# A change to a kernel

A Trainium2 kernel in raw Bass. Each change is traced through the code before it is run; then its result is given, and at the end why.

## The inputs

The reference program's inputs, by name, type and shape:

~~~text
x: float32 [64, 128, 128]
adj: float32 [64, 128, 128]
L0_gnn_att_w: float32 [256]
L0_gnn_att_b: float32 []
L1_gnn_W1: float32 [256, 128]
L1_gnn_b1: float32 [128]
L1_gnn_W2: float32 [128, 128]
L1_gnn_b2: float32 [128]
L1_gnn_gamma: float32 [128]
L1_gnn_beta: float32 [128]
~~~

## The kernel

This version passes the check below. Parts that the changes do not touch are left out, as marked.

~~~python
from contextlib import ExitStack
import concourse.bass as bass
from concourse import mybir
NB = 64
N = 128
D = 128
GB = 4
NG = NB // GB
W = GB * N
CH = 4
T = CH * 128
TILES = GB + 1
# ... lines 13 to 20 left out
ROW_STEPS, COL_STEPS, DENSE_ROW_STEPS = 28, 14, 8
# ... lines 22 to 31 left out
GROUP_STEPS = """loaded adj_loaded adjt_loaded xt_loaded xm2 lr sqx x2 x2m lpn pn pcl at1 at2 xcol lrc rowsb rowst_ps rowst d2 bj_ps
lg bjs esig esigc lse den nm denc lnn lnd ls lsc uu ucl l1 l2 qe q2e w0 dl w1 wt mm sw xmp sqm sws uqm lun un zz ez
ga tx hh bns bna vare lv rs x1s x1a x1t_ps x1t scan degs dega off offc mid rank vt bsq bdiff bad
held bc bm rbm rpn xmr mmr run th dec rd newton
fin1 fin2 fin3 fbns fbna fvare flv frs fout stored rows frows cols""".split()
# ... lines 37 to 39 left out
def two_graph_layers(nc, x_n, x_t, adj_n, adj_t, att_w, att_b, W1, b1, W2, b2, gamma, beta,
                     c_f32, c_fp16, c_sel, out, groups=NG):
    with ExitStack() as ctx:
        def sb(name, shape, dt=F32):
            return ctx.enter_context(nc.sbuf_tensor(name, shape, dt))
        sem = {n: ctx.enter_context(nc.semaphore(f"s_{n}"))
                                 for n in GROUP_STEPS + ["e_" + b for b in BATCH_STEPS] + ONCE_STEPS
                                 + ["dense_" + d for d in DENSE_STEPS]
                                 }
# ... lines 49 to 89 left out
        sqx, bjs, esig, lse, den, nm, lnn, lnd, ls, uw, ucl, l1, l2, qe, q2e, w0, dl, w1, wt = (
            sb(n, [128, W]) for n in "sqx bjs esig lse den nm lnn lnd ls uw ucl l1 l2 qe q2e w0 dl w1 wt".split())
# ... lines 92 to 107 left out
        lrs = sb("lrs", [128, 2 * GB])
        sws = sb("sws", [128, 2 * GB])
# ... lines 110 to 113 left out
        offc = sb("offc", [128, GB])
# ... lines 115 to 140 left out
        g_x1, g_x1t, g_hi, g_hj = xts[:, 0:128], xts[:, 128:256], xts[:, 256:384], xts[:, 384:512]
        g_h, g_z, g_sq, g_o = xm2[:, 0:128], xm2[:, 128:256], xm2[:, 256:384], xm2[:, 384:512]
        g_adj, g_adjt, g_rows, g_out = adjs[:, 0:128], adjt[:, 0:128], sqx[:, 0:128], fo[:, 0:128]
        g_ss, g_lv, g_r, g_w, g_deg, g_var, g_lv2, g_rs = (fbns[:, k:k + 1] for k in range(8))
        g_tiny = dict(vare=g_var, rs=g_rs, ra=fbns[:, 8:9], rb=fbns[:, 9:10], rsn=fbns[:, 10:11])
        g_bns, g_mv = bns[:, 0:6], mv[:, 0:2]
        banks = [ctx.enter_context(nc.psum_tensor(f"bank{k}", [128, 512], F32)) for k in range(8)]
        vg_ps, h_ps, y_ps = (b[:, :] for b in banks[0:3])
        o_ps, ie_ps, off_ps = banks[3][:, 0:128], banks[3][:, 128:128 + CH], banks[3][:, 136:136 + GB]
        lg_ps = banks[4][:, :]
        d2_ps = banks[5][:, :]
# ... lines 152 to 158 stand in the diff
            return t[:, bass.ds(b * width, width)]
        def cut(u):
            return slice(128 * u, 128 * (u + 1))
        def wide(a):
            return a.rearrange("p (b n) -> p b n", b=GB)
        def spread(col):
            return col.unsqueeze(2).to_broadcast([128, GB, 128])
        def settle(eng):
            eng.wait_ge(sem["ones"], 2)
        class Chain:
            def __init__(self, eng, sem_, steps):
# ... lines 170 to 186 left out
        def reuse(g, k):
            if first(g) and k < 3:
                return None
            return TILES * g + k - (5, 3, 3, 2, 2)[k] + 1
        def first(g):
            return isinstance(g, int) and g == 0
# ... lines 193 to 203 left out
        def _(sp):
# ... lines 205 to 224 left out
            def load_x(g):
                if not first(g):
                    sp.wait_ge(sem["d2"], g)
                    sp.wait_ge(sem["lr"], g)
# ... lines 229 to 253 left out
        def _(pool):
            tt = nc.gpsimd.tensor_tensor
            ones_c = ones_f[:, 0:GB]
            cols, rows = Chain(pool, sem["cols"], COL_STEPS), Chain(pool, sem["rows"], ROW_STEPS)
# ... lines 258 to 264 left out
            def rank_edges(g):
                settle(pool)
                pool.wait_ge(sem["scan"], g + 1)
                pool.wait_ge(sem["offc"], g + 1)
                if not first(g):
                    pool.wait_ge(sem["vt"], g)
                tt(wide(rank[:, :]), wide(scan[:, :]), spread(offc[:, :]), ALU.add).then_inc(sem["rank"], 1)
# ... lines 272 to 274 left out
            def weights(g):
# ... lines 276 to 291 left out
            def hold(g):
# ... lines 293 to 295 left out
                pool.wait_ge(sem["cols"], COL_STEPS * g + COL_STEPS)
# ... lines 297 to 300 left out
            def cols_1(g):
                cols.start(g)
# ... lines 303 to 308 left out
                cols(tt(vv[:, BB, :], c["bc"], ones_c, ALU.mult), wait=False)
                cols(tt(vv[:, X2, :], c["x2"], ones_c, ALU.mult), wait=False)
# ... lines 311 to 314 left out
                cols(tt(c["hbm"], c["bm"], half_c[:, :], ALU.mult))
                cols(tt(c["be"], c["hbm"], c["bc"], ALU.mult), wait=False)
            def cols_2(g):
                pool.wait_ge(sem["at1"], g + 1)
                pool.wait_ge(sem["at2"], g + 1)
                cols(tt(c["dat"], c["at1"], c["at2"], ALU.subtract))
                pool.wait_ge(sem["rpn"], g + 1)
                cols(tt(c["fac0"], c["dat"], c["rpn"], ALU.mult))
                cols(tt(c["fac"], c["fac0"], half_c[:, :], ALU.mult))
                pool.wait_ge(sem["lrc"], g + 1)
                cols(tt(vv[:, RR, :], lrs[:, 1:2 * GB:2], c["fac"], ALU.mult), wait=False)
                cols(tt(c["lcol"], lrs[:, 0:2 * GB:2], c["fac"], ALU.mult))
                cols(tt(vv[:, LL, :], c["lcol"], attb[:, :].to_broadcast([128, GB]), ALU.add))
            def split_rows(g):
# ... lines 329 to 331 left out
                cols(tt(rowsb[:, 0:ROWS], vals[:, :], ones_r, ALU.mult))
                cols(tt(q1[:, :], vals[:, :], rowsb[:, 0:ROWS], ALU.subtract))
                cols(tt(rowsb[:, ROWS:2 * ROWS], q1[:, :], ones_r, ALU.mult))
                cols(tt(q2[:, :], q1[:, :], rowsb[:, ROWS:2 * ROWS], ALU.subtract))
                tt(rowsb[:, 2 * ROWS:3 * ROWS], q2[:, :], ones_r, ALU.mult).then_inc(sem["rowsb"], 1)
                pool.wait_ge(sem["rowsb"], g + 1)
                cols.end()
            def rows_1(g):
                rows.start(g)
                pool.wait_ge(sem["held"], g + 1)
                pool.wait_ge(sem["sws"], g + 1)
                rows(tt(c["c1"], sws[:, 0:2 * GB:2], sws[:, 1:2 * GB:2], ALU.add))
# ... lines 344 to 392 left out
            def finish(g):
# ... lines 394 to 402 left out
                pool.wait_ge(sem["e_osb"], GB * g + GB)
# ... lines 404 to 408 left out
            def body(a, b, e, f):
                if b is not None:
                    hold(b)
                if a is not None:
                    cols_1(a)
                    cols_2(a)
                    split_rows(a)
                if b is not None:
                    rows_1(b)
                    rows_2(b)
                    rows_3(b)
                    rows_4(b)
                    h_part(b)
# ... lines 422 to 431 stand in the diff
        @block.scalar
        def _(act):
            fn = nc.scalar.activation
            nc.scalar.preload_act_table_set("natural_log_exp_and_others")
            act.wait_ge(sem["const"], 16 * 11)
            act.wait_ge(sem["ones"], 1)
            fn(selb[:, :], self_, ACT.Copy).then_inc(sem["selb"], 1)
            fn(identb[:, :], ident, ACT.Copy).then_inc(sem["selb"], 1)
            fn(colb[:, :], col_i1, ACT.Copy).then_inc(sem["selb"], 1)
            def l0_x(g):
                act.wait_ge(sem["xt_loaded"], 16 * g + 16)
                if not first(g):
                    act.wait_ge(sem["d2"], g)
                fn(xm2[:, :], xts[:, :], ACT.Copy, scale=-2.0).then_inc(sem["xm2"], 1)
                settle(act)
                act.wait_ge(sem["loaded"], 16 * g + 16)
# ... lines 448 to 458 stand in the diff
                act.wait_ge(sem["lpn"], g + 1)
                fn(c["pn"], c["lpn"], ACT.Exp, scale=0.5).then_inc(sem["pn"], 1)
            def l0_atanh(g):
                act.wait_ge(sem["pcl"], g + 1)
                fn(c["at1"], c["pcl"], ACT.Ln, bias=one1[:, :]).then_inc(sem["at1"], 1)
                fn(c["at2"], c["pcl"], ACT.Ln, bias=one1[:, :], scale=-1.0).then_inc(sem["at2"], 1)
            def l0_rows(g):
                act.wait_ge(sem["rowst_ps"], g + 1)
                if not first(g):
                    act.wait_ge(sem["d2"], g)
                    act.wait_ge(sem["bj_ps"], g)
                    act.wait_ge(sem["lg"], g)
                fn(rowst[:, :], rt_ps[0:PARTS * ROWS, :], ACT.Copy).then_inc(sem["rowst"], 1)
            def l0_bc(g):
                act.wait_ge(sem["bj_ps"], g + 1)
                if not first(g):
                    act.wait_ge(sem["den"], g)
                fn(bjs[:, :], bj_ps, ACT.Copy).then_inc(sem["bjs"], 1)
# ... lines 477 to 481 left out
            def l0_lse(g):
                act.wait_ge(sem["esigc"], g + 1)
                if not first(g):
                    act.wait_ge(sem["q2e"], g)
                fn(lse[:, :], esig[:, :], ACT.Ln, bias=one1[:, :]).then_inc(sem["lse"], 1)
            def l0_logs(g):
                act.wait_ge(sem["nm"], g + 1)
                fn(lnn[:, :], nm[:, :], ACT.Ln).then_inc(sem["lnn"], 1)
                act.wait_ge(sem["denc"], g + 1)
                fn(lnd[:, :], den[:, :], ACT.Ln).then_inc(sem["lnd"], 1)
# ... lines 492 to 500 left out
            def l0_w0(g):
                act.wait_ge(sem["q2e"], g + 1)
                if not first(g):
                    act.wait_ge(sem["wt"], g)
                fn(w0[:, :], q2e[:, :], ACT.Exp, scale=-1.0).then_inc(sem["w0"], 1)
            def l0_m(g):
                act.wait_ge(sem["sw"], g + 1)
                if not first(g):
                    act.wait_ge(sem["rows"], ROW_STEPS * g - ROW_STEPS + 1)
                fn(sws[:, :], sw_ps, ACT.Copy).then_inc(sem["sws"], 1)
                act.wait_ge(sem["xmp"], g + 1)
                if not first(g):
                    act.wait_ge(sem["mmr"], g)
                fn(sqm[:, :], m_ps, ACT.Square).then_inc(sem["sqm"], 1)
            def l0_un(g):
                act.wait_ge(sem["uqm"], g + 1)
                fn(c["lun"], c["uqm"], ACT.Ln).then_inc(sem["lun"], 1)
                act.wait_ge(sem["lun"], g + 1)
                fn(c["un"], c["lun"], ACT.Exp, scale=0.5).then_inc(sem["un"], 1)
            def l0_ez(g):
                act.wait_ge(sem["zz"], g + 1)
                fn(c["ez"], c["zz"], ACT.Exp, scale=2.0).then_inc(sem["ez"], 1)
# ... lines 523 to 527 left out
            def l0_x1t(g):
# ... lines 529 to 531 left out
                fn(x1t[:, :], lg_ps, ACT.Copy).then_inc(sem["x1t"], 1)
# ... lines 533 to 536 left out
            def split0(g, half):
                act.wait_ge(sem["e_tab"], 2 * g + half + 1)
                if not first(g):
                    act.wait_ge(sem["e_hps"], TILES * g)
                fn(tb[:, 2 * half:2 * half + 2, 0, :], tab_ps[half].rearrange("p (b k) -> p b k", b=2),
                   ACT.Copy).then_inc(sem["e_t0"], 1)
            def split1(g, half):
                act.wait_ge(sem["e_r1"], 2 * g + half + 1)
                fn(tb[:, 2 * half:2 * half + 2, 1, :], r1[:, half, :].rearrange("p (b k) -> p b k", b=2),
                   ACT.Copy).then_inc(sem["e_t1"], 1)
            def distance(g, k):
                q = TILES * g + k
# ... lines 549 to 560 left out
            def relu(g, k):
                q = TILES * g + k
                act.wait_ge(sem["e_hps"], q + 1)
                if not (first(g) and k == 0):
                    act.wait_ge(sem["e_yps"], q)
                fn(ht[:, :], h_ps, ACT.Relu, bias=b1c[:, :]).then_inc(sem["e_ht"], 1)
            def keep_y(g, k):
                q, s = TILES * g + k, slot(k)
                act.wait_ge(sem["e_yps"], q + 1)
                if reuse(g, k) is not None:
                    act.wait_ge(sem["e_ops"], GB * g if k == 0 else GB * g + k - 2)
                    act.wait_ge(sem["e_lnv"], reuse(g, k))
                fn(z[:, s, :], y_ps, ACT.Copy).then_inc(sem["e_z"], 1)
                if not (first(g) and k == 0):
                    act.wait_ge(sem["e_ss"], q)
                for n in range(CH):
                    last = fn(sq[:, cut(n)], y_ps[:, cut(n)], ACT.Square, accum_out=ss[:, s, n:n + 1])
                last.then_inc(sem["e_ss"], 1)
            def inv_std(g, k):
                q, s = TILES * g + k, slot(k)
                act.wait_ge(sem["e_ss"], q + 1)
                fn(lnv[:, s, :], ss[:, s, :], ACT.Ln, scale=1.0 / D, bias=eps1[:, :]).then_inc(sem["e_lnv"], 1)
                act.wait_ge(sem["e_lnv"], q + 1)
                if reuse(g, k) is not None:
                    act.wait_ge(sem["e_sit"], reuse(g, k))
                fn(rstd[:, s, :], lnv[:, s, :], ACT.Exp, scale=-0.5).then_inc(sem["e_rstd"], 1)
            def finish(g):
                act.wait_ge(sem["fvare"], g + 1)
                fn(f["lv"], f["vare"], ACT.Ln).then_inc(sem["flv"], 1)
                act.wait_ge(sem["flv"], g + 1)
                fn(f["rs"], f["lv"], ACT.Exp, scale=-0.5).then_inc(sem["frs"], 1)
            def store(g):
                act.wait_ge(sem["fout"], g + 1)
                act.dma_start(grp(out, g), fo[:, :]).then_inc(sem["stored"], 16)
# ... lines 595 to 673 stand in the diff
                with act.Fori(0, NB) as b:
                    act.wait_ge(sem["dense_loaded"], 32 * b + 32)
                    fn(g_x1, bt(x1_all, b), ACT.Copy).then_inc(sem["dense_x1"], 1)
                    act.wait_ge(sem["dense_x1t_ps"], b + 1)
                    fn(g_x1t, lg_ps[:, 0:128], ACT.Copy).then_inc(sem["dense_x1t"], 1)
                    act.wait_ge(sem["dense_hps"], b + 1)
                    fn(g_hi, h_ps[:, 0:128], ACT.Identity, bias=b1c[:, :]).then_inc(sem["dense_hidden_ready"], 1)
                    fn(g_hj, h_ps[:, 128:256], ACT.Copy).then_inc(sem["dense_hidden_ready"], 1)
                    with act.Fori(0, N) as i:
                        q = N * b + i
                        act.wait_ge(sem["dense_z"], q + 1)
# ... lines 685 to 691 left out
                        fn(g_o[:, bass.ds(i, 1)], o_ps[:, 0:1], ACT.Copy).then_inc(sem["dense_hidden_ready"], 1)
# ... lines 693 to 698 left out
        def _(dve):
            v = nc.vector
            tt, ts, stt = v.tensor_tensor, v.tensor_scalar, v.scalar_tensor_tensor
# ... lines 702 to 711 left out
            ts(w2s[:, :], w2s[:, :], -1.0 / D, None, ALU.mult).then_inc(sem["w2sum"], 1)
            dve.wait_ge(sem["b2c"], 1)
            ts(b2s[:, :], b2s[:, :], -1.0 / D, None, ALU.mult).then_inc(sem["b2c"], 1)
            dve.wait_ge(sem["w2sum"], 2)
            ts(w2c[:, :], w2[:, :], w2s[:, :], None, ALU.add).then_inc(sem["w2c"], 1)
            dve.wait_ge(sem["b2c"], 2)
            ts(b2c[:, :], b2b[:, :], b2s[:, :], None, ALU.add).then_inc(sem["b2c"], 1)
# ... lines 719 to 722 left out
            setup(ts(b2p[:, 0, :], b2c[:, :], 1.0, None, ALU.mult))
            setup(tt(b2r[:, :], b2c[:, :], b2p[:, 0, :], ALU.subtract))
            setup(ts(b2p[:, 1, :], b2r[:, :], 1.0, None, ALU.mult))
            setup(tt(b2p[:, 2, :], b2r[:, :], b2p[:, 1, :], ALU.subtract))
            setup(ts(b2k[:, :], b2p[:, 0, :], ident[:, 0:1], None, ALU.mult))
# ... lines 728 to 731 left out
            def x_sq(g):
                dve.wait_ge(sem["sqx"], g + 1)
                if not first(g):
                    dve.wait_ge(sem["held"], g)
                    dve.wait_ge(sem["cols"], COL_STEPS * g)
                v.tensor_reduce(c["x2"], wide(sqx[:, :]), AX_X, ALU.add).then_inc(sem["x2"], 1)
                dve.wait_ge(sem["x2"], g + 1)
                ts(c["x2m"], c["x2"], MIN_NORM, None, ALU.max).then_inc(sem["x2m"], 1)
                ts(c["bc"], c["x2"], -1.0, 1.0, ALU.mult, ALU.add).then_inc(sem["bc"], 1)
                dve.wait_ge(sem["bc"], g + 1)
                if not first(g):
                    dve.wait_ge(sem["rbm"], g)
                ts(c["bm"], c["bc"], MIN_NORM, None, ALU.max).then_inc(sem["bm"], 1)
            def reciprocals(g):
                dve.wait_ge(sem["bm"], g + 1)
                v.reciprocal(c["rbm"], c["bm"]).then_inc(sem["rbm"], 1)
# ... lines 748 to 753 stand in the diff
            def pairs_a(g):
                dve.wait_ge(sem["d2"], g + 1)
                if not first(g):
                    dve.wait_ge(sem["lnn"], g)
                    dve.wait_ge(sem["lnd"], g)
                ts(nm[:, :], d2_ps, TINY, None, ALU.max).then_inc(sem["nm"], 1)
                dve.wait_ge(sem["bjs"], g + 1)
                for u in range(GB):
                    last = stt(den[:, cut(u)], bjs[:, cut(u)], c["bc"][:, u:u + 1], d2_ps[:, cut(u)], ALU.mult, ALU.add)
                last.then_inc(sem["den"], 1)
                dve.wait_ge(sem["den"], g + 1)
                ts(den[:, :], den[:, :], MIN_NORM, None, ALU.max).then_inc(sem["denc"], 1)
            def pairs_b(g):
# ... lines 767 to 770 left out
                ts(ls[:, :], ls[:, :], LOG_MIN_NORM, None, ALU.max).then_inc(sem["lsc"], 1)
# ... lines 772 to 775 left out
            def clip_u(g):
# ... lines 777 to 780 left out
                ts(ucl[:, :], uw[:, :], CLIP, None, ALU.min).then_inc(sem["ucl"], 1)
            def dot_x(g):
                dve.wait_ge(sem["mm"], g + 1)
                tt(xmp[:, :], m_ps, grp(x_all, g), ALU.mult).then_inc(sem["xmp"], 1)
                dve.wait_ge(sem["xmp"], g + 1)
                if not first(g):
                    dve.wait_ge(sem["rows"], ROW_STEPS * g)
                v.tensor_reduce(c["xmr"], wide(xmp[:, :]), AX_X, ALU.add).then_inc(sem["xmr"], 1)
            def dot_m(g):
                dve.wait_ge(sem["sqm"], g + 1)
                v.tensor_reduce(c["mmr"], wide(sqm[:, :]), AX_X, ALU.add).then_inc(sem["mmr"], 1)
            def clip_uq(g):
                dve.wait_ge(sem["rows"], ROW_STEPS * g + UQ_STEP)
                ts(c["uqm"], c["uq"], MIN_NORM, None, ALU.max).then_inc(sem["uqm"], 1)
            def recip_un(g):
                dve.wait_ge(sem["un"], g + 1)
                v.reciprocal(c["run"], c["un"]).then_inc(sem["run"], 1)
            def tanh(g):
                dve.wait_ge(sem["ez"], g + 1)
                ts(c["e1"], c["ez"], 1.0, None, ALU.add).then_inc(sem["th"], 1)
                dve.wait_ge(sem["th"], 3 * g + 1)
                v.reciprocal(c["re"], c["e1"]).then_inc(sem["th"], 1)
                dve.wait_ge(sem["th"], 3 * g + 2)
                ts(c["th"], c["re"], -2.0, 1.0, ALU.mult, ALU.add).then_inc(sem["th"], 1)
            def recip_de(g):
                dve.wait_ge(sem["rows"], ROW_STEPS * g + DE_STEP)
                ts(c["dec"], c["de"], MIN_NORM, None, ALU.max).then_inc(sem["dec"], 1)
                dve.wait_ge(sem["dec"], g + 1)
                v.reciprocal(c["rd"], c["dec"]).then_inc(sem["rd"], 1)
# ... lines 810 to 814 left out
            def norm0_a(g):
# ... lines 816 to 830 left out
                ts(c["vare"], mv[:, 1:2 * GB:2], LN_EPS, None, ALU.add).then_inc(sem["vare"], 1)
            def norm0_b(g):
                rows.start(g)
                dve.wait_ge(sem["rs"], g + 1)
                newton(c, rows)
                if not first(g):
                    dve.wait_ge(sem["x1t_ps"], g)
                    dve.wait_ge(sem["x1a"], g)
                for u in range(GB):
                    last = ts(x1s[:, cut(u)], hh[:, cut(u)], mv[:, 2 * u:2 * u + 1], c["rsn"][:, u:u + 1],
                              ALU.subtract, ALU.mult)
                last.then_inc(sem["x1s"], 1)
            def ranks_a(g):
# ... lines 844 to 850 left out
                ts(c["dg"], scan[:, 127:W:128], 1.0, None, ALU.mult).then_inc(sem["degs"], 1)
                dve.wait_ge(sem["degs"], g + 1)
                ts(bt(deg_all, g, GB), c["dg"], 1.0, None, ALU.mult).then_inc(sem["dega"], 1)
                ts(bt(half_all, g, GB), c["dg"], 0.5, -0.5, ALU.mult, ALU.add).then_inc(sem["dega"], 1)
            def ranks_b(g):
                dve.wait_ge(sem["off"], g + 1)
                if not first(g):
                    dve.wait_ge(sem["rank"], g)
                    dve.wait_ge(sem["mid"], g)
                ts(offc[:, :], off_ps, 1.0, None, ALU.mult).then_inc(sem["offc"], 1)
                dve.wait_ge(sem["offc"], g + 1)
                dve.wait_ge(sem["dega"], 2 * g + 2)
                tt(bt(mid_all, g, GB), offc[:, :], bt(half_all, g, GB), ALU.add).then_inc(sem["mid"], 1)
            def split_r1(g, half):
                dve.wait_ge(sem["e_t0"], 2 * g + half + 1)
                if not first(g):
                    dve.wait_ge(sem["e_t1"], 2 * g)
                    dve.wait_ge(sem["e_t2b"], 2 * g)
                tt(r1[:, half, :].rearrange("p (b k) -> p b k", b=2), tab_ps[half].rearrange("p (b k) -> p b k", b=2),
                   tb[:, 2 * half:2 * half + 2, 0, :], ALU.subtract).then_inc(sem["e_r1"], 1)
# ... lines 871 to 874 left out
            def row_hot(g, k):
                q, s = TILES * g + k, slot(k)
                dve.wait_ge(sem["e_absd"], q + 1)
                if reuse(g, k) is not None:
                    dve.wait_ge(sem["e_hps"], reuse(g, k))
                    dve.wait_ge(sem["e_ie"], reuse(g, k))
                if k == 0:
                    for u in range(GB):
                        last = ts(si[:, s, cut(u)], absd[:, cut(u)], bt(half_all, GB * g + u, 1), None, ALU.is_le)
                else:
                    last = ts(si[:, s, :], absd[:, :], bt(half_all, GB * g + k - 1, 1), None, ALU.is_le)
                last.then_inc(sem["e_si"], 1)
            def col_hot(g, k):
                q, s = TILES * g + k, slot(k)
                dve.wait_ge(sem["e_vg"], q + 1)
                if reuse(g, k) is not None:
                    dve.wait_ge(sem["e_hps"], reuse(g, k))
                tt(sj[:, s, :], vg_ps, rank_tail if k == 0 else rank_main, ALU.is_equal).then_inc(sem["e_sj"], 1)
            def ie_copy(g, k):
                q, s = TILES * g + k, slot(k)
# ... lines 895 to 897 left out
                ts(ies[:, s, :], ie_ps, 1.0, None, ALU.mult).then_inc(sem["e_ies"], 1)
            def row_hot_t(g, k):
                q, s = TILES * g + k, slot(k)
                dve.wait_ge(sem["e_rstd"], q + 1)
                dve.wait_ge(sem["e_ies"], q + 1)
                if reuse(g, k) is not None:
                    dve.wait_ge(sem["e_ops"], GB * g if k == 0 else GB * g + k - 1 - (0, 2, 2, 2, 2)[k] + 1)
                for n in range(CH):
                    last = ts(sit[:, s, cut(n)], iota_i1, ies[:, s, n:n + 1], rstd[:, s, n:n + 1],
                              ALU.is_equal, ALU.mult)
                last.then_inc(sem["e_sit"], 1)
            def gamma_out(g, u):
                dve.wait_ge(sem["e_ops"], GB * g + u + 1)
                if not first(g):
                    dve.wait_ge(sem["fin2"], g)
                tt(osb[:, cut(u)], o_ps, gab[:, :], ALU.mult).then_inc(sem["e_osb"], 1)
            def finish_a(g):
# ... lines 915 to 923 left out
                dve.wait_ge(sem["fbna"], g + 1)
                ts(f["vare"], fmv[:, 1:2 * GB:2], LN_EPS, None, ALU.add).then_inc(sem["fvare"], 1)
            def finish_b(g):
                frows.start(g)
                dve.wait_ge(sem["frs"], g + 1)
                newton(f, frows)
                if not first(g):
                    dve.wait_ge(sem["stored"], 16 * g)
                for u in range(GB):
                    last = ts(fo[:, cut(u)], fin1[:, cut(u)], fmv[:, 2 * u:2 * u + 1], f["rsn"][:, u:u + 1],
# ... lines 934 to 1014 stand in the diff
            dve.wait_ge(sem["nall"], 2)
            ts(okn[:, 0:GB * groups], y_ps[:, 0:GB * groups], float(CAP), None, ALU.is_le).then_inc(sem["okn"], 1)
            ts(fl[:, 1:2], y_ps[:, 128:129], 0.0, None, ALU.is_le).then_inc(sem["okn"], 1)
            dve.wait_ge(sem["okn"], 2)
            v.tensor_reduce(fl[:, 2:3], okn[:, 0:GB * groups], AX_X, ALU.min).then_inc(sem["okn"], 1)
            dve.wait_ge(sem["okn"], 3)
            tt(fl[:, 3:4], fl[:, 1:2], fl[:, 2:3], ALU.mult).then_inc(sem["flagf"], 1)
            dve.wait_ge(sem["flagf"], 1)
            dve.wait_ge(sem["e_osb"], GB * groups)
            ts(flagi[:, :], fl[:, 3:4], -1.0, 1.0, ALU.mult, ALU.add).then_inc(sem["flag"], 1)
            def dense():
                drows = Chain(dve, sem["dense_rows"], DENSE_ROW_STEPS)
                with dve.Fori(0, NB) as b:
                    with dve.Fori(0, N) as i:
# ... lines 1029 to 1031 left out
                        ts(g_h, g_hj, g_hi[:, bass.ds(i, 1)], 0.0, ALU.add, ALU.max).then_inc(sem["dense_h"], 1)
# ... lines 1033 to 1048 left out
                    dve.wait_ge(sem["dense_rows"], drows.base + drows.k)
                    ts(g_var, g_mv[:, 1:2], LN_EPS, None, ALU.add).then_inc(sem["dense_var"], 1)
                    dve.wait_ge(sem["dense_rs"], b + 1)
                    newton(g_tiny, drows)
                    dve.wait_ge(sem["dense_stored"], 16 * b + 16)
                    ts(g_out, g_rows, g_mv[:, 0:1], g_tiny["rsn"], ALU.subtract, ALU.mult).then_inc(sem["dense_out"], 1)
            where_dense(dve, dense)
        @block.tensor
        def _(pe):
            mm = nc.tensor.matmul
            pe.wait_ge(sem["const"], 16 * 11)
# ... lines 1060 to 1075 stand in the diff
                for u in range(GB):
                    last = mm(bj_ps[:, cut(u)], selv[:, BB, u, :], rowst[:, :], start=True, stop=True)
                last.then_inc(sem["bj_ps"], 1)
                if not first(g):
                    pe.wait_ge(sem["esig"], g)
                if not (isinstance(g, int) and g < 2):
                    pe.wait_ge(sem["e_r1"], 2 * g - 2)
                for u in range(GB):
                    mm(lg_ps[:, cut(u)], rowst[:, :], selv[:, RR, u, :], start=True, stop=False)
                    last = mm(lg_ps[:, cut(u)], selv[:, LL, u, :], rowst[:, :], start=False, stop=True)
                last.then_inc(sem["lg"], 1)
            def gram(g):
                pe.wait_ge(sem["xm2"], g + 1)
                if not first(g):
                    pe.wait_ge(sem["nm"], g)
                    pe.wait_ge(sem["den"], g)
                for u in range(GB):
                    d2 = d2_ps[:, cut(u)]
                    mm(d2, xts[:, cut(u)], xm2[:, cut(u)], start=True, stop=False)
                    mm(d2, rowst[:, :], selv[:, X2, u, :], start=False, stop=False)
                    last = mm(d2, selv[:, X2, u, :], rowst[:, :], start=False, stop=True)
                last.then_inc(sem["d2"], 1)
            def with_x(g):
# ... lines 1099 to 1101 left out
                pe.wait_ge(sem["bjs"], g + 1)
                pe.wait_ge(sem["xcol"], g + 1)
                for u in range(GB):
                    last = mm(sw_ps[:, 2 * u:2 * u + 2], wt[:, cut(u)], onex2[:, 2 * u:2 * u + 2], start=True, stop=True)
                last.then_inc(sem["sw"], 1)
                for u in range(GB):
                    last = mm(m_ps[:, cut(u)], wt[:, cut(u)], bt(x_all, GB * g + u), start=True, stop=True)
                last.then_inc(sem["mm"], 1)
            def turn_x1(g, a):
                pe.wait_ge(sem["x1s"], g + 1)
                pe.wait_ge(sem["esig"], groups if a is None else a + 1)
                if not first(g):
                    pe.wait_ge(sem["e_r1"], 2 * g)
# ... lines 1115 to 1127 stand in the diff
                if half == 1:
                    pe.wait_ge(sem["hh"], g + 1)
                for u in range(2):
                    last = mm(tab_ps[half][:, 256 * u:256 * u + 256], x1t[:, cut(2 * half + u)], w1c[:, :], start=True, stop=True)
                last.then_inc(sem["e_tab"], 1)
            def row_ranks(g, k):
                q, s = TILES * g + k, slot(k)
                pe.wait_ge(sem["e_si"], q + 1)
                pe.wait_ge(sem["vt"], g + 1)
                if not (first(g) and k == 0):
                    pe.wait_ge(sem["e_sj"], q)
# ... lines 1139 to 1144 left out
            def row_numbers(g, k, a):
                q, s = TILES * g + k, slot(k)
                pe.wait_ge(sem["e_si"], q + 1)
                pe.wait_ge(sem["offc"], groups if a is None else a + 1)
                if not (first(g) and k == 0):
                    pe.wait_ge(sem["e_ies"], q)
                if k > 3:
                    pe.wait_ge(sem["e_osb"], GB * g + k - 3)
                elif not first(g):
                    pe.wait_ge(sem["e_osb"], GB * g)
# ... lines 1155 to 1157 left out
            def gather(g, k):
                q, s = TILES * g + k, slot(k)
# ... lines 1160 to 1170 left out
            def second(g, k):
                q = TILES * g + k
                pe.wait_ge(sem["e_ht"], q + 1)
                if not (first(g) and k == 0):
                    pe.wait_ge(sem["e_z"], q)
                    pe.wait_ge(sem["e_ss"], q)
                for n in range(CH):
                    mm(y_ps[:, cut(n)], onesb[:, :], b2k[0:PARTS, :], start=True, stop=False)
                    last = mm(y_ps[:, cut(n)], ht[:, cut(n)], w2c[:, :], start=False, stop=True)
                last.then_inc(sem["e_yps"], 1)
            def add_rows(g, k):
                q, s = TILES * g + k, slot(k)
                pe.wait_ge(sem["e_sit"], q + 1)
                pe.wait_ge(sem["e_z"], q + 1)
                pe.wait_ge(sem["e_ies"], TILES * g + min(k + 2, TILES - 1) + 1)
                if not (first(g) and k == 1):
                    pe.wait_ge(sem["e_osb"], GB * g + k - 1)
                mm(o_ps, sit[:, 0, cut(k - 1)], z[:, 0, cut(k - 1)], start=True, stop=False)
                for n in range(CH):
# ... lines 1190 to 1240 stand in the diff
                if b is not None:
                    row_ranks(b, 0)
                if e is not None:
                    add_rows(e, 4)
            run_groups(pe, body)
            pe.wait_ge(sem["dega"], 2 * groups)
            pe.wait_ge(sem["badr"], 1)
            mm(y_ps[:, 0:GB * groups], ones_f, deg_all[:, 0:GB * groups], start=True, stop=True).then_inc(sem["nall"], 1)
            mm(y_ps[:, 128:129], ones_f, fl[:, 0:1], start=True, stop=True).then_inc(sem["nall"], 1)
            def dense():
                with pe.Fori(0, NB) as b:
# ... lines 1252 to 1305 left out
~~~

## The check

Each version is built for the chip and then run in the instruction-level simulator with its race detector on. The run must end, and the outputs must be finite and agree with the reference within bounds. A version can fail by a data race, a semaphore race, a deadlock, NaN or inf, wrong values, a read of memory that it has not written, or a refusal by the build. The simulator fills memory that was never written with NaN and refuses most reads of bytes that still belong to an earlier tile.

## Change 1, to the kernel above

~~~diff
--- before.py
+++ after.py
@@ -152,7 +152,8 @@
         m_ps = banks[7][:, :]
         tab_ps = [banks[4][:, :], banks[7][:, :]]
         bj_ps = banks[6][:, :]
-        lr_ps, rt_ps, sw_ps = banks[6][:, 0:8], banks[6][:, 64:128].bitcast(BF16), banks[6][:, 128:136]
+        lr_ps = banks[3][:, 144:152]
+        rt_ps, sw_ps = banks[6][:, 64:128].bitcast(BF16), banks[6][:, 128:136]
         def grp(t, g, width=W):
             return t[:, bass.ds(g * width, width)]
         def bt(t, b, width=128):
@@ -422,10 +423,9 @@
                 if a is not None:
                     rank_edges(a)
                     badness(a)
+                    weights(a)
                 if b is not None:
                     keep_x1(b)
-                if a is not None:
-                    weights(a)
                 if e is not None:
                     finish(e)
             run_groups(pool, body)
@@ -448,11 +448,6 @@
                 if not first(g):
                     act.wait_ge(sem["x2"], g)
                 fn(sqx[:, :], grp(x_all, g), ACT.Square).then_inc(sem["sqx"], 1)
-            def l0_lr(g):
-                act.wait_ge(sem["lr"], g + 1)
-                if not first(g):
-                    act.wait_ge(sem["cols"], COL_STEPS * g)
-                fn(lrs[:, :], lr_ps, ACT.Copy).then_inc(sem["lrc"], 1)
             def l0_norm(g):
                 act.wait_ge(sem["x2m"], g + 1)
                 fn(c["lpn"], c["x2m"], ACT.Ln).then_inc(sem["lpn"], 1)
@@ -595,79 +590,80 @@
             def body(a, b, e, f):
                 if a is not None:
                     l0_x(a)
-                if b is not None:
-                    l0_m(b)
+                if e is not None:
+                    relu(e, 0)
                 if a is not None:
                     l0_norm(a)
-                    l0_lr(a)
-                if e is not None:
-                    relu(e, 0)
+                if e is not None:
+                    distance(e, 2)
                 if a is not None:
                     l0_atanh(a)
-                if e is not None:
-                    distance(e, 2)
-                if b is not None:
-                    l0_un(b)
                 if e is not None:
                     keep_y(e, 0)
                     inv_std(e, 0)
                 if b is not None:
-                    l0_ez(b)
+                    l0_m(b)
+                if e is not None:
+                    relu(e, 1)
                 if a is not None:
                     l0_rows(a)
                 if e is not None:
-                    relu(e, 1)
                     distance(e, 3)
-                if a is not None:
-                    l0_bc(a)
-                if e is not None:
                     keep_y(e, 1)
                     inv_std(e, 1)
+                if b is not None:
+                    l0_un(b)
+                if a is not None:
+                    l0_bc(a)
+                if e is not None:
+                    relu(e, 2)
+                if b is not None:
+                    l0_ez(b)
+                if e is not None:
+                    distance(e, 4)
                 if a is not None:
                     l0_esig(a)
+                if e is not None:
+                    keep_y(e, 2)
+                    inv_std(e, 2)
+                if a is not None:
+                    l0_lse(a)
                 if f is not None:
                     finish(f)
                 if e is not None:
-                    relu(e, 2)
-                    distance(e, 4)
+                    relu(e, 3)
+                if a is not None:
+                    l0_logs(a)
+                if e is not None:
+                    keep_y(e, 3)
+                    inv_std(e, 3)
                 if b is not None:
                     l0_rs(b)
-                if a is not None:
-                    l0_lse(a)
-                if e is not None:
-                    keep_y(e, 2)
-                    inv_std(e, 2)
-                if a is not None:
-                    l0_logs(a)
                 if f is not None:
                     store(f)
-                if e is not None:
-                    relu(e, 3)
                 if a is not None:
                     l0_u(a)
+                if e is not None:
+                    relu(e, 4)
                 if b is not None:
                     l0_x1t(b)
-                if e is not None:
-                    keep_y(e, 3)
-                    inv_std(e, 3)
                 if a is not None:
                     l0_at(a)
                 if e is not None:
-                    relu(e, 4)
+                    keep_y(e, 4)
+                    inv_std(e, 4)
                 if b is not None:
                     split0(b, 0)
                     distance(b, 0)
                     split1(b, 0)
-                if e is not None:
-                    keep_y(e, 4)
-                    inv_std(e, 4)
+                if a is not None:
+                    l0_w0(a)
                 if b is not None:
                     split0(b, 1)
                     distance(b, 1)
                     split1(b, 1)
                 if a is not None:
                     bad(a)
-                    l0_w0(a)
             run_groups(act, body)
             act.wait_ge(sem["stored"], 16 * groups)
             def dense():
@@ -748,6 +744,11 @@
                 dve.wait_ge(sem["pn"], g + 1)
                 ts(c["pcl"], c["pn"], CLIP, None, ALU.min).then_inc(sem["pcl"], 1)
                 v.reciprocal(c["rpn"], c["pn"]).then_inc(sem["rpn"], 1)
+            def keep_lr(g):
+                dve.wait_ge(sem["lr"], g + 1)
+                if not first(g):
+                    dve.wait_ge(sem["cols"], COL_STEPS * g)
+                ts(lrs[:, :], lr_ps, 1.0, None, ALU.mult).then_inc(sem["lrc"], 1)
             def clip_esig(g):
                 dve.wait_ge(sem["esig"], g + 1)
                 ts(esig[:, :], esig[:, :], SIG_MAX, None, ALU.min).then_inc(sem["esigc"], 1)
@@ -934,81 +935,81 @@
                               ALU.subtract, ALU.mult)
                 last.then_inc(sem["fout"], 1)
             def body(a, b, e, f):
-                if b is not None:
-                    dot_x(b)
                 if a is not None:
                     ranks_a(a)
+                    keep_lr(a)
+                if e is not None:
+                    col_hot(e, 1)
+                if a is not None:
                     x_sq(a)
-                if b is not None:
-                    dot_m(b)
-                if a is not None:
+                if e is not None:
+                    row_hot(e, 2)
+                if a is not None:
+                    ranks_b(a)
                     reciprocals(a)
-                    ranks_b(a)
                 if e is not None:
                     ie_copy(e, 0)
                     ie_copy(e, 1)
-                    col_hot(e, 1)
-                if b is not None:
-                    clip_uq(b)
-                if e is not None:
-                    row_hot(e, 2)
-                if b is not None:
-                    recip_un(b)
-                if f is not None:
-                    finish_a(f)
-                if b is not None:
-                    tanh(b)
+                if b is not None:
+                    dot_x(b)
                 if e is not None:
                     row_hot_t(e, 0)
                     ie_copy(e, 2)
                     col_hot(e, 2)
                     row_hot(e, 3)
-                if a is not None:
-                    clip_esig(a)
-                if b is not None:
-                    recip_de(b)
+                if b is not None:
+                    dot_m(b)
                 if f is not None:
-                    finish_b(f)
+                    finish_a(f)
+                if b is not None:
+                    clip_uq(b)
                 if e is not None:
                     row_hot_t(e, 1)
+                if b is not None:
+                    recip_un(b)
+                    tanh(b)
+                if e is not None:
                     ie_copy(e, 3)
                     col_hot(e, 3)
                     row_hot(e, 4)
-                if b is not None:
-                    norm0_a(b)
-                if a is not None:
-                    pairs_a(a)
+                if f is not None:
+                    finish_b(f)
+                if a is not None:
+                    clip_esig(a)
                 if e is not None:
                     gamma_out(e, 0)
                     row_hot_t(e, 2)
-                if b is not None:
-                    norm0_b(b)
-                if e is not None:
                     ie_copy(e, 4)
                     col_hot(e, 4)
                 if a is not None:
+                    pairs_a(a)
+                if b is not None:
+                    recip_de(b)
+                if a is not None:
                     pairs_b(a)
+                if b is not None:
+                    norm0_a(b)
                 if e is not None:
                     gamma_out(e, 1)
                     row_hot_t(e, 3)
                 if a is not None:
                     clip_u(a)
                 if b is not None:
+                    norm0_b(b)
+                if e is not None:
+                    gamma_out(e, 2)
+                    row_hot_t(e, 4)
+                if b is not None:
                     split_r1(b, 0)
                     split_t2(b, 0)
+                    split_r1(b, 1)
                     row_hot(b, 0)
-                if e is not None:
-                    gamma_out(e, 2)
-                if b is not None:
-                    split_r1(b, 1)
-                if e is not None:
-                    row_hot_t(e, 4)
-                if b is not None:
                     split_t2(b, 1)
+                if e is not None:
+                    gamma_out(e, 3)
+                if b is not None:
                     col_hot(b, 0)
                     row_hot(b, 1)
-                if e is not None:
-                    gamma_out(e, 3)
             run_groups(dve, body)
             dve.wait_ge(sem["bad"], groups)
             v.tensor_reduce(fl[:, 0:1], bad_all[:, 0:groups], AX_X, ALU.add).then_inc(sem["badr"], 1)
@@ -1060,16 +1061,22 @@
             pe.wait_ge(sem["selb"], 3)
             pe.wait_ge(sem["w2c"], 1)
             pe.wait_ge(sem["b2c"], 10)
-            def logits_raw(g):
+            def logits_raw(g, e):
                 pe.wait_ge(sem["xt_loaded"], 16 * g + 16)
                 if not first(g):
-                    pe.wait_ge(sem["sws"], g)
+                    pe.wait_ge(sem["offc"], g)
+                    pe.wait_ge(sem["lrc"], g)
+                if e is not None and not first(e):
+                    pe.wait_ge(sem["e_ies"], TILES * e)
+                    pe.wait_ge(sem["e_osb"], GB * e)
                 for u in range(GB):
                     last = mm(lr_ps[:, 2 * u:2 * u + 2], xts[:, cut(u)], wlr[:, :], start=True, stop=True)
                 last.then_inc(sem["lr"], 1)
             def turn_rows(g):
                 pe.wait_ge(sem["rowsb"], g + 1)
-                pe.wait_ge(sem["lrc"], g + 1)
+                if not first(g):
+                    pe.wait_ge(sem["sws"], g)
+                    pe.wait_ge(sem["bjs"], g)
                 nc.tensor.transpose(rt_ps, rowsb[:, :], identb[:, :]).then_inc(sem["rowst_ps"], 1)
             def spread_rows(g):
                 pe.wait_ge(sem["rowst"], g + 1)
@@ -1115,13 +1122,9 @@
                 for u in range(GB):
                     last = nc.tensor.transpose(lg_ps[:, cut(u)], x1s[:, cut(u)], ident)
                 last.then_inc(sem["x1t_ps"], 1)
-            def offsets(g, e):
+            def offsets(g):
                 pe.wait_ge(sem["degs"], g + 1)
-                if not first(g):
-                    pe.wait_ge(sem["offc"], g)
-                if e is not None and not first(e):
-                    pe.wait_ge(sem["e_ies"], TILES * e)
-                    pe.wait_ge(sem["e_osb"], GB * e)
+                pe.wait_ge(sem["lrc"], g + 1)
                 mm(off_ps, tri, c["dg"], start=True, stop=True).then_inc(sem["off"], 1)
             def tables(g, half):
                 pe.wait_ge(sem["x1t"], g + 1)
@@ -1190,51 +1193,53 @@
                     last = mm(o_ps, sit[:, s, cut(n)], z[:, s, cut(n)], start=False, stop=(n == CH - 1))
                 last.then_inc(sem["e_ops"], 1)
             def body(a, b, e, f):
-                if b is not None:
-                    with_x(b)
-                if a is not None:
-                    logits_raw(a)
-                    offsets(a, e)
+                if a is not None:
+                    logits_raw(a, e)
                 if e is not None:
                     gather(e, 0)
                     row_ranks(e, 1)
+                if a is not None:
+                    offsets(a)
+                if e is not None:
                     row_numbers(e, 0, a)
+                    second(e, 0)
+                if b is not None:
+                    with_x(b)
+                if e is not None:
                     row_numbers(e, 1, a)
-                    second(e, 0)
-                if a is not None:
-                    turn_rows(a)
                 if e is not None:
                     gather(e, 1)
                     row_ranks(e, 2)
                     row_numbers(e, 2, a)
                 if a is not None:
+                    turn_rows(a)
+                if e is not None:
+                    second(e, 1)
+                if a is not None:
                     spread_rows(a)
-                if e is not None:
-                    second(e, 1)
-                if a is not None:
-                    gram(a)
                 if e is not None:
                     gather(e, 2)
                     row_ranks(e, 3)
                     row_numbers(e, 3, a)
+                if a is not None:
+                    gram(a)
+                if e is not None:
                     second(e, 2)
                     add_rows(e, 1)
                 if e is not None:
                     gather(e, 3)
                     row_ranks(e, 4)
                     row_numbers(e, 4, a)
-                if b is not None:
-                    turn_x1(b, a)
-                if e is not None:
                     second(e, 3)
                     add_rows(e, 2)
                 if e is not None:
                     gather(e, 4)
                 if b is not None:
+                    turn_x1(b, a)
+                if e is not None:
+                    second(e, 4)
+                if b is not None:
                     tables(b, 0)
-                if e is not None:
-                    second(e, 4)
-                if b is not None:
                     tables(b, 1)
                 if e is not None:
                     add_rows(e, 3)
~~~

### Trace

1. The hunks, in order.
- Names: `lr_ps` moves from `banks[6][:, 0:8]` to `banks[3][:, 144:152]`, joining `o_ps` (0:128), `ie_ps` (128:132) and `off_ps` (136:140).
- Pool body: `weights(a)` now precedes `keep_x1(b)`.
- ACT: `l0_lr` is removed (waits on `lr` and `cols`, increment of `lrc`).
- ACT body: reordered around the `e` tiles. `l0_m(b)` is later, `l0_lse(a)` comes before `finish(f)`, and `l0_w0(a)` is earlier.
- DVE: `keep_lr` is added (reads `lr_ps`, writes `lrs`, increments `lrc`).
- DVE body: reordered. `finish_b(f)` now precedes `clip_esig(a)`, and `dot_x(b)` is later.
- PE: `logits_raw(g, e)` takes the waits `offc`, `lrc`, `e_ies`, `e_osb`. `turn_rows` drops `lrc` and takes `sws`, `bjs`. `offsets(g)` waits for `degs`, `lrc`.
- PE body: reordered. `with_x(b)`, `turn_rows(a)`, `gram(a)` and `turn_x1(b, a)` are later.

2. Sizes and legality. Columns 144:152 are 8 fp32 values, which end at byte 608 of a 2048-byte bank and are disjoint from the other three users. `keep_lr` is a Vector `ts` from PSUM to SBUF in fp32 with one PSUM input, which is legal. `lrs` is `[128, 2 * GB]` = 8 columns, matching `lr_ps`. `logits_raw` writes all 8 columns (u = 0..3, two each) before `lr` rises. Closed.

3. Bank 3 sharing. The Trainium skill's page on PSUM says that two engines in one bank and quadrant collide even at disjoint columns. Can PE write there while DVE reads?
- `logits_raw(g, e)` follows the previous trip's reads. `offc >= g` covers `ranks_b(g-1)` and `lrc >= g` covers `keep_lr(g-1)`. `e_ies >= TILES * e` covers `ie_copy(e-1, 4)`, and `e_osb >= GB * e` covers `gamma_out(e-1, 3)`.
- `offsets(g)` waits for `lrc >= g + 1`, so `keep_lr(g)` has finished.
- `row_numbers(e, k, a)` waits for `offc >= a + 1` and for `e_ies >= q`.
- `add_rows(e, 1)` waits for `e_ies >= TILES*e + 4`, and `row_numbers(e, 4)` waits for `e_osb >= GB*e + 1`.

Each PE write is thus behind the preceding DVE read. Closed for the printed waits.

4. Accumulation bits. A `start=True` into bank 3 clears the bits of the whole bank. `add_rows` is the accumulation printed there, and its `start=True` to `stop` run is contiguous in PE program order. `logits_raw` and `offsets` are single matmuls outside that run. Closed by `start=(n...)`-style grouping inside one function: `start=True, stop=False` followed by `start=False` with nothing between.

5. Bank 6 after the move. `turn_rows(g)` overwrites columns 64:128 after `with_x(g-1)` wrote `sw_ps` and ACT read it: `sws >= g` covers that read. The ACT read of `bj_ps` for g-1 is covered by `bjs >= g`. `spread_rows` then waits for `rowst >= g + 1`, so the ACT read of `rt_ps` is done. `sws` for g-1 comes from `l0_m(b)`, which precedes `l0_rows(a)` on ACT, and `with_x(b)` precedes `turn_rows(a)` on PE. Closed.

6. `lrs` producer. `cols_2` on Pool waits for `lrc >= g + 1`, and DVE now increments it once per group. `keep_lr` waits for `cols >= COL_STEPS * g`, so Pool has finished reading the former `lrs`. Closed.

7. Start of a trip: do the new orders cycle? The DVE run is `ranks_a(a)`, `keep_lr(a)`, `col_hot(e, 1)`, `x_sq(a)`, `row_hot(e, 2)`, `ranks_b(a)`. PE issues `logits_raw`, `gather(e, 0)` and `row_ranks(e, 1)` before `offsets`, so `lr` and `e_vg` are served before `off` is needed. ACT runs `l0_x(a)`, `relu(e, 0)`, `l0_norm(a)`, `distance(e, 2)`. `l0_norm` needs `x2m` from `x_sq(a)`, which DVE issues before `row_hot(e, 2)`. No cycle here; the omitted lines of `distance` and `gather` are not relied on.

8. Middle of a trip. ACT `l0_m(b)` needs `xmp` from `dot_x(b)`, which DVE issues after `ie_copy(e, 1)`. PE issues `with_x(b)` and then `row_numbers(e, 1, a)`, and neither needs `l0_m(b)`. `l0_rows(a)` needs `turn_rows(a)`, which needs `sws` from `l0_m(b)`, already earlier on ACT. ACT `distance(e, 3)` follows and releases `row_hot(e, 3)`. No cycle.

9. The `f` work against the `a` work. The new ACT order is `l0_esig(a)`, `keep_y(e, 2)`, `inv_std(e, 2)`, `l0_lse(a)`, `finish(f)`. The new DVE order is `row_hot(e, 4)`, `finish_b(f)`, `clip_esig(a)`. Can both sides advance?
- DVE `finish_b(f)` has `dve.wait_ge(sem["frs"], g + 1)`. The increment is in ACT `finish(f)`: `fn(f["rs"], f["lv"], ACT.Exp, scale=-0.5).then_inc(sem["frs"], 1)`.
- ACT reaches `finish(f)` only past `l0_lse(a)`, which has `act.wait_ge(sem["esigc"], g + 1)` with g = a.
- `esigc` is incremented by DVE `clip_esig(a)`: `ALU.min).then_inc(sem["esigc"], 1)`.
- DVE reaches `clip_esig(a)` only past `finish_b(f)`.

So DVE waits for ACT and ACT waits for DVE. A wait in an engine's instruction stream is passed in program order on both engines, so neither can step over it.

10. Could a count already be satisfied? Take a = 3 and f = 0, if the offsets are one group per stage. `frs` is 0 and `finish_b(0)` needs 1. `esigc` is 3 from groups 0, 1 and 2, and `l0_lse(3)` needs 4. Neither is met early, because each semaphore rises once per group at the one printed place. Before the change, ACT had `finish(f)` ahead of `l0_lse(a)` and DVE had `clip_esig(a)` ahead of `finish_b(f)`, so each side gave before it asked.

11. Do a and f exist in one call? `run_groups` is left out. The stages follow one another: `spread_rows` with `2 * g - 2` on `e_r1` implies b = a - 1, and `row_ranks(b, 0)` feeds `gather(e, 0)` of the next trip. `finish(e)` on Pool feeds `finish_a(f)` of the next. With NG = 64 // 4 = 16 groups, a four-stage pipeline has trips with all four present. Earlier trips with f None pass this place: `finish` and `finish_b` are skipped, and `clip_esig(a)` answers `l0_lse(a)`.

12. Remaining places, briefly. On Pool, `weights(a)` waits for `w0` from ACT, behind `split1(b, 0)`. That needs `split_r1(b, 0)` on DVE, whose `norm0_b(b)` waits for `x1a >= g`, the previous group's `keep_x1`. So moving `keep_x1(b)` behind `weights(a)` closes no cycle in the printed lines. `turn_x1(b, a)` needs `x1s` and `esig`, neither of which depends on later PE work.

13. Weighing. The bank 3 move is ordered by its new waits. The fault is the crossed order of `finish(f)`/`l0_lse(a)` on ACT and `finish_b(f)`/`clip_esig(a)` on DVE. It is independent of timing and is met in the first trip that has both a and f. The forecast is that the run stops there, with ACT on `esigc` and DVE on `frs` and the other engines piling up behind them: a deadlock.

Verdict before the run: it deadlocks (chance of passing: 3 in 100).

### Result

The version deadlocked.

~~~text
DeadlockException: Deadlock detected!
simulate(): machine quiescent with 27 timeline(s) still parked — deadlock:
  core 0 I-115: parked on SemWait { wait: SyncWait { sync_type: semaphore, id: 172, ant_name: Some("s_vt"), wait_mode: sem_ge_reg, wait_value: None, wait_reg: Some("SP_tmp_108") }, receive_overhead_ns: 0 }
  core 0 I-1411: parked on SemWait { wait: SyncWait { sync_type: semaphore, id: 124, ant_name: Some("s_esigc"), wait_mode: sem_ge_imm, wait_value: Some(4), wait_reg: None }, receive_overhead_ns: 4 }
  core 0 I-2644: parked on SemWait { wait: SyncWait { sync_type: semaphore, id: 195, ant_name: Some("s_frs"), wait_mode: sem_ge_imm, wait_value: Some(1), wait_reg: None }, receive_overhead_ns: 7 }
[cut]
~~~

## Trying a fix

Step 9 found this fault. I-1411 is parked on `s_esigc` for 4, the `l0_lse(a)` wait for group 3; I-2644 is parked on `s_frs` for 1, the `finish_b(f)` wait for group 0. A repair must uncross one engine's order; `finish(f)` on ACT needs only `fvare`, already served.

~~~diff
--- before.py
+++ after.py
@@ -627,8 +627,8 @@
                     keep_y(e, 2)
                     inv_std(e, 2)
-                if a is not None:
-                    l0_lse(a)
                 if f is not None:
                     finish(f)
+                if a is not None:
+                    l0_lse(a)
                 if e is not None:
                     relu(e, 3)
~~~

ACT now issues `finish(f)` after `inv_std(e, 2)`. Its `fvare` comes from `finish_a(f)`, and `second(e, 2)` needs nothing behind `finish_b(f)`. So `frs` rises, DVE reaches `clip_esig(a)`, and `l0_lse(a)` gets `esigc`. No count changes. The remaining printed orders trace without another cycle. The risk is a second deadlock or a bank race in left-out waits that the stop hid, since no trip with all four stages had finished. Chance of passing: 85 in 100.

The patched version passed the check.

The run confirms that uncrossing ACT's order is enough in the simulator; the patched version was not run on a chip. The patch cures the cycle and adds no wait. It gives up one part of the change, `l0_lse(a)` ahead of `finish(f)`. Moving `clip_esig(a)` ahead of `finish_b(f)` on DVE is another place, not run. "needs only `fvare`" is too strong: `finish(f)` also waits on `flv`, which it increments itself.

## Why change 1 failed

The deciding rule, from the code, is that on two in-order engines an increment may not stand behind a wait whose answer lies, on the other engine, behind the wait for that same increment. Before the change each engine issued its increment ahead of its wait.

A chip would be harmed: the Trainium skill's page on debugging hangs names an unsatisfiable set of semaphore waits as a cause of hangs, and its PSUM page states that ScalarE and VectorE queues are strict FIFO. Not run on a chip.

The trace in hindsight. Step 9 decided it, and the values step 10 says are needed match the message, which does not print the present counts. Step 4 misquotes: "`start=(n...)`-style grouping" is not in `add_rows`; the later matmuls there have `start=False, stop=(n == CH - 1)`.

The result settles step 11's doubt, which rested on the left-out `run_groups`: a and f do meet in one trip. Steps 3, 7, 8 and 12 lean on functions left out in part (`row_numbers`, `row_ranks`, `distance`, `with_x`) or, for the bodies of `weights` and `keep_x1`, wholly; step 12's wait of `weights(a)` on `w0` is thus not in the printed lines. The patched version, which differs from the failing one only in the moved call, supports their no-cycle findings, and step 3's ordering, in the simulator.

To carry over. When blocks of two in-order engines are reordered in a pipelined body, check for each pair of swapped blocks that one engine's increment is not behind a wait that the other engine answers only after its own wait for that increment. A chain of such waits through further engines closes a cycle in the same way.
